# Decoder layer: constant loads moved to the start on the Activation queue, packed coefficient and bias inputs, and cross-chunk butterfly steps done a pair at a time

A Trainium2 kernel in Tile, reviewed for correctness before it was run.

## The reference

~~~python
import numpy as np
import jax
import jax.numpy as jnp
def _softmax(x, axis=-1):
    return jax.nn.softmax(x, axis=axis)
def _gelu(x):
    return jax.nn.gelu(x, approximate=True)
def _silu(x):
    return jax.nn.silu(x)
def _sigmoid(x):
    return jax.nn.sigmoid(x)
def _layernorm(x, axis=-1, eps=1e-05):
    m = jnp.mean(x, axis=axis, keepdims=True)
    v = jnp.var(x, axis=axis, keepdims=True)
    return (x - m) / jnp.sqrt(v + eps)
def _scatter_add(tgt, idx, src, axis=0):
    return tgt.at[idx].add(src)
def _segment_sum(src, seg, n):
    return jax.ops.segment_sum(src, seg, n)
kernel_name = 'mk_seq_postln_d1_jaxref_r4_9f0d09'
def setup_inputs(seed: int=0):
    np.random.seed(seed)
    _w = jnp.asarray
    def _L0_attn_setup():
        import jax, jax.numpy as jnp
        import numpy as np
        NUM_HEADS = 16
        LORA_SCALE = 32.0 / 8.0
        ROPE_BASE = 10000.0
        def make_sincos(seq_len, dim):
            pos = jnp.arange(seq_len, dtype=jnp.float32)
            i = jnp.arange(0, dim, 2, dtype=jnp.float32) / dim
            theta = pos[:, None] / ROPE_BASE ** i[None, :]
            return (jnp.sin(theta), jnp.cos(theta))
        def apply_rope(x, sin, cos):
            x_even = x[..., 0::2]
            x_odd = x[..., 1::2]
            rot_even = x_even * cos - x_odd * sin
            rot_odd = x_even * sin + x_odd * cos
            return jnp.stack([rot_even, rot_odd], axis=-1).reshape(x.shape)
        key = jax.random.key(seed)
        ks = jax.random.split(key, 9)
        B, T, D, R = (4, 512, 256, 8)
        s = 1.0 / np.sqrt(D)
        return {'query': jax.random.normal(ks[0], (B, T, D), dtype=jnp.float32), 'wq': jax.random.normal(ks[1], (D, D), dtype=jnp.float32) * s, 'wk': jax.random.normal(ks[2], (D, D), dtype=jnp.float32) * s, 'wv': jax.random.normal(ks[3], (D, D), dtype=jnp.float32) * s, 'wo': jax.random.normal(ks[4], (D, D), dtype=jnp.float32) * s, 'Aq': jax.random.normal(ks[5], (D, R), dtype=jnp.float32) * s, 'Bq': jax.random.normal(ks[6], (R, D), dtype=jnp.float32) * 0.01, 'Av': jax.random.normal(ks[7], (D, R), dtype=jnp.float32) * s, 'Bv': jax.random.normal(ks[8], (R, D), dtype=jnp.float32) * 0.01}
    _L0_attn_in = _L0_attn_setup()
    def _L0_ffn_setup():
        import jax, jax.numpy as jnp
        import numpy as np
        D_MODEL = 256
        EXPANSION = 4
        D_HIDDEN = D_MODEL * EXPANSION
        NUM_STAGES = int(np.log2(D_HIDDEN))
        def butterfly(y, weights, dim):
            lead = y.shape[:-1]
            for stage in range(weights.shape[0]):
                s = 2 ** stage
                nb = dim // (2 * s)
                yr = y.reshape(*lead, nb, 2, s)
                a = yr[..., 0, :]
                b = yr[..., 1, :]
                w = weights[stage].reshape(nb, s, 2, 2)
                na = w[..., 0, 0] * a + w[..., 0, 1] * b
                nb2 = w[..., 1, 0] * a + w[..., 1, 1] * b
                y = jnp.stack([na, nb2], axis=-2).reshape(*lead, dim)
            return y
        key = jax.random.key(seed)
        ks = jax.random.split(key, 6)
        B, S = (4, 512)
        x = jax.random.normal(ks[0], (B, S, D_MODEL), jnp.float32)
        W_exp = jax.random.normal(ks[1], (D_MODEL, D_HIDDEN), jnp.float32) * 0.02
        b_exp = jnp.zeros((D_HIDDEN,), jnp.float32)
        up_weights = jax.random.normal(ks[2], (NUM_STAGES, D_HIDDEN // 2, 2, 2), jnp.float32) * 0.02
        up_bias = jnp.zeros((D_HIDDEN,), jnp.float32)
        down_weights = jax.random.normal(ks[3], (NUM_STAGES, D_HIDDEN // 2, 2, 2), jnp.float32) * 0.02
        W_con = jax.random.normal(ks[4], (D_HIDDEN, D_MODEL), jnp.float32) * 0.02
        b_con = jnp.zeros((D_MODEL,), jnp.float32)
        down_bias = jnp.zeros((D_MODEL,), jnp.float32)
        return dict(x=x, W_exp=W_exp, b_exp=b_exp, up_weights=up_weights, up_bias=up_bias, down_weights=down_weights, W_con=W_con, b_con=b_con, down_bias=down_bias)
    _L0_ffn_in = _L0_ffn_setup()
    _d = {'L0_attn_query': _L0_attn_in['query'], 'L0_attn_wq': _L0_attn_in['wq'], 'L0_attn_wk': _L0_attn_in['wk'], 'L0_attn_wv': _L0_attn_in['wv'], 'L0_attn_wo': _L0_attn_in['wo'], 'L0_attn_Aq': _L0_attn_in['Aq'], 'L0_attn_Bq': _L0_attn_in['Bq'], 'L0_attn_Av': _L0_attn_in['Av'], 'L0_attn_Bv': _L0_attn_in['Bv'], 'L0_ffn_W_exp': _L0_ffn_in['W_exp'], 'L0_ffn_b_exp': _L0_ffn_in['b_exp'], 'L0_ffn_up_weights': _L0_ffn_in['up_weights'], 'L0_ffn_up_bias': _L0_ffn_in['up_bias'], 'L0_ffn_down_weights': _L0_ffn_in['down_weights'], 'L0_ffn_W_con': _L0_ffn_in['W_con'], 'L0_ffn_b_con': _L0_ffn_in['b_con'], 'L0_ffn_down_bias': _L0_ffn_in['down_bias']}
    _x0 = _d['L0_attn_query']
    _d['L0_attn_query'] = jax.random.normal(jax.random.fold_in(jax.random.key(seed), 1), (16, 512, 256), dtype=_x0.dtype)
    del _x0
    return _d
def reference(L0_attn_query, L0_attn_wq, L0_attn_wk, L0_attn_wv, L0_attn_wo, L0_attn_Aq, L0_attn_Bq, L0_attn_Av, L0_attn_Bv, L0_ffn_W_exp, L0_ffn_b_exp, L0_ffn_up_weights, L0_ffn_up_bias, L0_ffn_down_weights, L0_ffn_W_con, L0_ffn_b_con, L0_ffn_down_bias):
    def _L0_attn_ref(query, wq, wk, wv, wo, Aq, Bq, Av, Bv):
        import jax, jax.numpy as jnp
        import numpy as np
        NUM_HEADS = 16
        LORA_SCALE = 32.0 / 8.0
        ROPE_BASE = 10000.0
        def make_sincos(seq_len, dim):
            pos = jnp.arange(seq_len, dtype=jnp.float32)
            i = jnp.arange(0, dim, 2, dtype=jnp.float32) / dim
            theta = pos[:, None] / ROPE_BASE ** i[None, :]
            return (jnp.sin(theta), jnp.cos(theta))
        def apply_rope(x, sin, cos):
            x_even = x[..., 0::2]
            x_odd = x[..., 1::2]
            rot_even = x_even * cos - x_odd * sin
            rot_odd = x_even * sin + x_odd * cos
            return jnp.stack([rot_even, rot_odd], axis=-1).reshape(x.shape)
        B, T, D = query.shape
        H = NUM_HEADS
        dh = D // H
        q = query @ wq + query @ Aq @ Bq * LORA_SCALE
        k = query @ wk
        v = query @ wv + query @ Av @ Bv * LORA_SCALE
        def split(x):
            return x.reshape(B, T, H, dh).transpose(0, 2, 1, 3)
        q, k, v = (split(q), split(k), split(v))
        sin, cos = make_sincos(T, dh)
        q = apply_rope(q, sin, cos)
        k = apply_rope(k, sin, cos)
        scores = jnp.einsum('bhqd,bhkd->bhqk', q, k) / jnp.sqrt(jnp.float32(dh))
        causal = jnp.triu(jnp.ones((T, T), dtype=bool), k=1)
        scores = jnp.where(causal[None, None], jnp.float32(-1000000000.0), scores)
        attn = jax.nn.softmax(scores, axis=-1)
        out = jnp.einsum('bhqk,bhkd->bhqd', attn, v)
        out = out.transpose(0, 2, 1, 3).reshape(B, T, D)
        return out @ wo
    def _L0_ffn_ref(x, W_exp, b_exp, up_weights, up_bias, down_weights, W_con, b_con, down_bias):
        import jax, jax.numpy as jnp
        import numpy as np
        D_MODEL = 256
        EXPANSION = 4
        D_HIDDEN = D_MODEL * EXPANSION
        NUM_STAGES = int(np.log2(D_HIDDEN))
        def butterfly(y, weights, dim):
            lead = y.shape[:-1]
            for stage in range(weights.shape[0]):
                s = 2 ** stage
                nb = dim // (2 * s)
                yr = y.reshape(*lead, nb, 2, s)
                a = yr[..., 0, :]
                b = yr[..., 1, :]
                w = weights[stage].reshape(nb, s, 2, 2)
                na = w[..., 0, 0] * a + w[..., 0, 1] * b
                nb2 = w[..., 1, 0] * a + w[..., 1, 1] * b
                y = jnp.stack([na, nb2], axis=-2).reshape(*lead, dim)
            return y
        h = jnp.einsum('bsd,dh->bsh', x, W_exp) + b_exp
        h = butterfly(h, up_weights, D_HIDDEN)
        h = jax.nn.gelu(h + up_bias, approximate=False)
        h = butterfly(h, down_weights, D_HIDDEN)
        y = jnp.einsum('bsh,hd->bsd', h, W_con) + b_con
        return y + down_bias
    x = L0_attn_query
    x = _layernorm(x + _L0_attn_ref(x, L0_attn_wq, L0_attn_wk, L0_attn_wv, L0_attn_wo, L0_attn_Aq, L0_attn_Bq, L0_attn_Av, L0_attn_Bv), axis=-1)
    x = _layernorm(x + _L0_ffn_ref(x, L0_ffn_W_exp, L0_ffn_b_exp, L0_ffn_up_weights, L0_ffn_up_bias, L0_ffn_down_weights, L0_ffn_W_con, L0_ffn_b_con, L0_ffn_down_bias), axis=-1)
    return x
_drawn_inputs = setup_inputs
def setup_inputs(seed=0):
    import zlib
    import numpy as np
    out = dict(_drawn_inputs(seed))
    spreads = {'L0_ffn_b_exp': (0.0, 0.1),
     'L0_ffn_up_bias': (0.0, 0.1),
     'L0_ffn_b_con': (0.0, 0.1),
     'L0_ffn_down_bias': (0.0, 0.1)}
    factors = {'L0_attn_Aq': 3.421, 'L0_attn_Bq': 3.472, 'L0_attn_Av': 3.265, 'L0_attn_Bv': 3.17}
    for name, (base, spread) in spreads.items():
        noise = np.random.default_rng([zlib.crc32(name.encode()), seed]).standard_normal(out[name].shape)
        drawn = base * np.exp(spread * noise) if base else spread * noise
        out[name] = jnp.asarray(drawn.astype(out[name].dtype))
    for name, factor in factors.items():
        out[name] = (out[name] * factor).astype(out[name].dtype)
    return out
~~~

## The kernel before

This version read memory that it had not written, or went out of bounds:

~~~text
RuntimeError: Attempt to read data for sbuf tensor wdn_109 (id: 17) accessed memory that's uninitialized
~~~

~~~python
from collections import deque
from contextlib import ExitStack
import numpy as np
import concourse.bass as bass
import concourse.tile as tile
from concourse import mybir
from concourse.masks import make_identity
from concourse._compat import with_exitstack
F32 = mybir.dt.float32
BF16 = mybir.dt.bfloat16
AF = mybir.ActivationFunctionType
ALU = mybir.AluOpType
PSUM = bass.MemoryType.PSUM
P = 128
NH = 16
DH = 16
HG = 32
NG = P // HG
NS = 10
NSP = 7
LN_EPS = 1e-5
MASKED = -float(2**30)
HUGE = 3.0e38
LORA_SCALE = 32.0 / 8.0
QK_SCALE = 1.0 / DH**0.5
BEHIND = 3
@with_exitstack
def decoder_layer(
    ctx: ExitStack,
    tc: tile.TileContext,
    x: bass.AP,
    xT: bass.AP,
    wq: bass.AP,
    wk: bass.AP,
    wv: bass.AP,
    wo: bass.AP,
    lora_in: bass.AP,
    wexpT: bass.AP,
    coef_up: bass.AP,
    coef_dn: bass.AP,
    up_bias: bass.AP,
    wcon: bass.AP,
    b_con: bass.AP,
    down_bias: bass.AP,
    rope: bass.AP,
    stages: bass.AP,
    out: bass.AP,
):
    nc = tc.nc
    B, T, D = x.shape
    NT = T // P
    NC = D // P
    DHID = wcon.shape[0]
    NHC = DHID // P
    DA = D + 1
    NQ = NC * 2
    const = ctx.enter_context(tc.tile_pool(name="const", bufs=1))
    small = ctx.enter_context(tc.tile_pool(name="small", bufs=2))
    ring2 = ctx.enter_context(tc.tile_pool(name="ring2", bufs=2))
    zpool = ctx.enter_context(tc.tile_pool(name="z", bufs=3))
    ppool = ctx.enter_context(tc.tile_pool(name="probs", bufs=3))
    hpool = ctx.enter_context(tc.tile_pool(name="hid", bufs=1))
    ps_w = ctx.enter_context(tc.tile_pool(name="ps_w", bufs=3, space=PSUM))
    ps_a = ctx.enter_context(tc.tile_pool(name="ps_a", bufs=1, space=PSUM))
    ps_b = ctx.enter_context(tc.tile_pool(name="ps_b", bufs=1, space=PSUM))
    ps_pv = ctx.enter_context(tc.tile_pool(name="ps_pv", bufs=1, space=PSUM))
    def bank(name, shape):
        return ps_w.tile(shape, F32, tag="w", name=name)
    wqk = const.tile([P, NC, 2 * D], F32, name="wqk")
    wv_sb = const.tile([P, NC, D], F32, name="wv_sb")
    wo_sb = const.tile([P, NC, D], F32, name="wo_sb")
    rope_sb = const.tile([P, 2, T], F32, name="rope_sb")
    lora = const.tile([8, 4, D], F32, name="lora")
    nc.scalar.dma_start(wqk[:, :, 0:D], wq.rearrange("(c p) e -> p c e", p=P))
    nc.sync.dma_start(lora, lora_in)
    xTs, zs = {}, {}
    def load_xT(b):
        xTs[b] = ring2.tile([P, NC, T], F32, tag="xT", name=f"xT_{b}")
        nc.sync.dma_start(xTs[b], xT[b].rearrange("(c p) t -> p c t", p=P))
    def load_x(b):
        zs[b] = zpool.tile([P, NT, D], F32, tag="z", name=f"z_{b}")
        nc.sync.dma_start(zs[b], x[b].rearrange("(t p) d -> p t d", p=P))
    load_xT(0)
    nc.scalar.dma_start(wqk[:, :, D : 2 * D], wk.rearrange("(c p) e -> p c e", p=P))
    nc.scalar.dma_start(wv_sb, wv.rearrange("(c p) e -> p c e", p=P))
    nc.sync.dma_start(rope_sb, rope)
    early = hpool.tile([P, NHC * T], F32, tag="h", name="early")
    ya = early[:, 0 : NHC * DA].rearrange("p (c d) -> p c d", d=DA)
    stage_bufs = {}
    def load_stages(pair):
        for i in range(2):
            side, c = divmod(2 * pair + i, NHC)
            if pair % 2 == 0:
                buf = small.tile([P, NSP, P], F32, tag="stg", name=f"stg_{side}_{c}")
            else:
                at = NHC * DA + i * NSP * P
                buf = early[:, at : at + NSP * P].rearrange("p (n q) -> p n q", q=P)
            nc.sync.dma_start(buf, stages[:, side, c])
            stage_bufs[side, c] = buf
    load_stages(0)
    nc.scalar.dma_start(ya, wexpT.rearrange("(c p) d -> p c d", p=P))
    load_stages(1)
    coefs = const.tile([P, 2, NS - NSP, NHC, 2], F32, name="coefs")
    ubias = const.tile([P, NHC], F32, name="ubias")
    wdn = const.tile([P, NHC, D], F32, name="wdn")
    bias2 = const.tile([P, 2, D], F32, name="bias2")
    def load_rest():
        nc.sync.dma_start(coefs[:, 0], coef_up)
        nc.sync.dma_start(coefs[:, 1], coef_dn)
        nc.sync.dma_start(ubias, up_bias)
        nc.sync.dma_start(wdn, wcon.rearrange("(c p) d -> p c d", p=P))
        nc.sync.dma_start(wo_sb, wo.rearrange("(c p) e -> p c e", p=P))
        nc.sync.dma_start(bias2[:, 0, :], b_con.partition_broadcast(P))
        nc.sync.dma_start(bias2[:, 1, :], down_bias.partition_broadcast(P))
    yb = const.tile([P, NHC, DA], F32, name="yb")
    wup = yb.rearrange("p c d -> p (c d)")[:, 0 : NC * DHID].rearrange(
        "p (c e) -> p c e", c=NC
    )
    hbias = const.tile([P, NHC], F32, name="hbias")
    causal = const.tile([P, T], F32, name="causal")
    nc.vector.memset(causal, 0.0)
    nc.gpsimd.affine_select(
        out=causal[:, T - P : T],
        in_=causal[:, T - P : T],
        pattern=[[-1, P]],
        compare_op=ALU.is_ge,
        fill=MASKED,
        base=0,
        channel_multiplier=1,
    )
    junk = const.tile([P, T], BF16, name="junk")
    ones_row = const.tile([NG, T], F32, name="ones_row")
    nc.vector.memset(ones_row, 1.0)
    zero_row = const.tile([NG, T], F32, name="zero_row")
    nc.vector.memset(zero_row, 0.0)
    ident = const.tile([P, P], F32, name="ident")
    make_identity(nc, ident)
    power = const.tile([P, NT], F32, name="power")
    nc.gpsimd.memset(power, -0.5)
    for n, w_sb in ((0, wqk), (2, wv_sb)):
        for c in range(NC):
            pl = bank(f"pl_{n}_{c}", [P, D])
            nc.tensor.matmul(
                pl, lora[:, n, c * P : (c + 1) * P], lora[:, n + 1, :], start=True, stop=True
            )
            nc.vector.scalar_tensor_tensor(
                w_sb[:, c, 0:D], pl, LORA_SCALE, w_sb[:, c, 0:D], ALU.mult, ALU.add
            )
    NR = 3
    qz, kz, vaugs, mxs = [], [], [], []
    for r in range(NR):
        qz.append([const.tile([P, 2, T], F32, name=f"qz{r}_{c}") for c in range(NC)])
        kz.append([const.tile([P, 2, T], F32, name=f"kz{r}_{c}") for c in range(NC)])
    for r in range(2):
        vaugs.append(const.tile([P, NT, NH, HG], F32, name=f"vaug{r}"))
    for c in range(NC):
        mxs.append(const.tile([P, NT, P], F32, name=f"mx{c}"))
    def slots(ap, first, count):
        return ap.rearrange("(g i) t -> g i t", i=HG)[:, first : first + count, :]
    def prepare_kz(r, engine):
        for c in range(NC):
            engine.memset(kz[r][c][:, 1, :], 0.0)
            nc.sync.dma_start(
                slots(kz[r][c][:, 1, :], 0, 1), ones_row.rearrange("g (o t) -> g o t", o=1)
            )
    def prepare_mx(c):
        nc.gpsimd.memset(mxs[c], 0.0)
    def prepare_vaug(r):
        nc.gpsimd.memset(vaugs[r][:, :, :, DH:HG], 1.0)
    prepare_kz(0, nc.gpsimd)
    def within_chunk(side, c, y, dst, cols):
        parts = {}
        def begin():
            parts["s"] = stage_bufs[side, c]
            parts["t"] = parts["s"][:, 0, :]
        def multiply(n):
            pb = bank(f"pb_{side}_{c}_{n}", [P, P])
            nc.tensor.matmul(pb, parts["s"][:, n, :], parts["t"], start=True, stop=True)
            t = small.tile([P, P], F32, tag="prod", name=f"prod_{side}_{c}_{n}", bufs=4)
            nc.scalar.copy(t, pb)
            parts["t"] = t
        def apply():
            pb = bank(f"pa_{side}_{c}", [P, cols])
            nc.tensor.matmul(pb, parts["t"], y[:, c, :], start=True, stop=True)
            nc.scalar.copy(dst[:, c, :], pb)
        def idle():
            pass
        yield begin, lambda: multiply(1)
        for n in range(2, NSP):
            yield idle, lambda n=n: multiply(n)
        yield idle, apply
    def in_turn(*tasks):
        return [t for several in zip(*tasks) for t in several]
    def across_chunks(side, s, c, y, cols):
        other = c ^ (1 << (s - NSP))
        parts = {}
        def begin():
            t = small.tile([P, cols], F32, tag="cross", name=f"cross_{side}_{s}_{c}", bufs=3)
            nc.scalar.activation(
                t, y[:, other, :], AF.Identity, scale=coefs[:, side, s - NSP, c, 1:2]
            )
            parts["t"] = t
        def rest():
            nc.vector.scalar_tensor_tensor(
                y[:, c, :], y[:, c, :], coefs[:, side, s - NSP, c, 0:1], parts["t"],
                ALU.mult, ALU.add,
            )
        return begin, rest
    def all_across(side, y, cols):
        stages = range(NSP, NS) if side == 0 else range(NS - 1, NSP - 1, -1)
        for s in stages:
            bit = 1 << (s - NSP)
            for c in range(NHC):
                if not c & bit:
                    yield across_chunks(side, s, c, y, cols)
                    yield across_chunks(side, s, c | bit, y, cols)
    def mixed(one, two):
        one, two = list(one), list(two)
        keyed = [((i + 0.5) / len(q), n, t) for n, q in enumerate((one, two)) for i, t in enumerate(q)]
        return [t for _, _, t in sorted(keyed, key=lambda k: k[:2])]
    def up_done(d, half):
        pt = bank(f"ptw_{d}_{half}", [P, 4, P])
        for n in range(4):
            nc.tensor.transpose(pt[:, n, :], ya[:, 4 * half + n, d * P : (d + 1) * P], ident)
        nc.vector.tensor_copy(
            wup[:, d, half * 4 * P : (half + 1) * 4 * P],
            pt.rearrange("p n q -> p (n q)"),
        )
    def idle():
        pass
    def all_within(side, y, cols):
        for pair in range(NHC // 2):
            yield from in_turn(
                *(within_chunk(side, c, y, y, cols) for c in (2 * pair, 2 * pair + 1))
            )
            if 4 * side + pair + 2 < NHC:
                yield idle, lambda n=4 * side + pair + 2: load_stages(n)
    def fold_end():
        yield from all_across(0, ya, DA)
        yield idle, lambda: nc.vector.tensor_add(
            hbias, ya[:, :, D : D + 1].rearrange("p c o -> p (c o)"), ubias
        )
        for d in range(NC):
            for half in range(2):
                yield idle, lambda d=d, half=half: up_done(d, half)
        yield idle, lambda: nc.vector.tensor_add(
            bias2[:, 0, :], bias2[:, 0, :], bias2[:, 1, :]
        )
    def fold_tasks():
        first = mixed(all_within(0, ya, DA), all_across(1, wdn, D))
        return first, mixed(all_within(1, wdn, D), fold_end())
    def project(b, side, c):
        pq = bank(f"pqk_{b}_{side}_{c}", [P, T])
        e = side * D + c * P
        for d in range(NC):
            nc.tensor.matmul(
                pq, wqk[:, d, e : e + P], xTs[b][:, d, :], start=(d == 0), stop=(d == NC - 1)
            )
        own = (qz, kz)[side][b % NR][c][:, 0, :]
        if side == 0:
            nc.vector.tensor_scalar(own, pq, QK_SCALE, None, ALU.mult)
        elif b == 0:
            nc.scalar.copy(own, pq)
        else:
            nc.vector.tensor_copy(own, pq)
        swap = ring2.tile([P, T], F32, tag="swap", name=f"swap_{b}_{side}_{c}", bufs=4)
        for e in range(2):
            nc.sync.dma_start(
                swap.rearrange("(i two) t -> i two t", two=2)[:, e, :],
                own.rearrange("(i two) t -> i two t", two=2)[:, 1 - e, :],
            )
        return swap
    def turn(b, side, c, step):
        swap = state["pr", b, side, c]
        z = (qz, kz)[side][b % NR][c]
        engine = nc.vector if b == 0 and side == 0 else nc.gpsimd
        if step == 0:
            engine.tensor_tensor(z[:, 0, :], z[:, 0, :], rope_sb[:, 0, :], ALU.mult)
            return
        if step == 1:
            engine.tensor_tensor(swap, swap, rope_sb[:, 1, :], ALU.mult)
            return
        engine.tensor_tensor(z[:, 0, :], z[:, 0, :], swap, ALU.add)
        if side == 0:
            nc.sync.dma_start(z[:, 1, :], z[:, 0, :])
            nc.sync.dma_start(
                slots(z[:, 1, :], 0, 1), zero_row.rearrange("g (o t) -> g o t", o=1)
            )
        else:
            for g in range(NG):
                odd = slice(HG * g + DH, HG * (g + 1))
                nc.sync.dma_start(z[odd, 1, :], z[odd, 0, :])
            nc.sync.dma_start(
                slots(z[:, 0, :], DH, 1), ones_row.rearrange("g (o t) -> g o t", o=1)
            )
    def project_v(b, t):
        pv = bank(f"pvv_{b}_{t}", [P, D])
        for d in range(NC):
            nc.tensor.matmul(
                pv,
                xTs[b][:, d, t * P : (t + 1) * P],
                wv_sb[:, d, :],
                start=(d == 0),
                stop=(d == NC - 1),
            )
        nc.scalar.copy(vaugs[b % 2][:, t, :, 0:DH], pv.rearrange("p (h i) -> p h i", i=DH))
    def largest(b, c, par, t, pair, other=0):
        n = (t + 1) * P
        pool, tag = (ps_b, "b") if other else (ps_a, "a")
        ps = pool.tile([P, 2, T], F32, tag=tag, name=f"pm_{b}_{c}_{par}_{t}_{pair}")
        q, k = qz[b % NR][c], kz[b % NR][c]
        mms = []
        for i in range(2):
            g = 2 * pair + i
            rows = slice(HG * g, HG * g + (HG if par else DH))
            mms.append(
                lambda i=i, rows=rows: nc.tensor.matmul(
                    ps[:, i, 0:n],
                    q[rows, par, t * P : n],
                    k[rows, par, 0:n],
                    start=True,
                    stop=True,
                )
            )
        def after():
            for i in range(2):
                g = 2 * pair + i
                col = HG * g + (0 if par else DH)
                nc.vector.tensor_tensor_reduce(
                    out=junk[:, 0:n],
                    in0=ps[:, i, 0:n],
                    in1=causal[:, T - n : T],
                    scale=-1.0,
                    scalar=HUGE,
                    op0=ALU.add,
                    op1=ALU.min,
                    accum_out=mxs[c][:, t, col : col + 1],
                )
        return mms, after
    def place_largest(b, c):
        pt = bank(f"ptm_{b}_{c}", [P, NT, P])
        for t in range(NT):
            nc.tensor.transpose(pt[:, t, :], mxs[c][:, t, :], ident)
        mT = ring2.tile([P, T], F32, tag="mT", name=f"mT_{b}_{c}", bufs=1)
        nc.scalar.copy(mT, pt.rearrange("p t q -> p (t q)"))
        q = qz[b % NR][c]
        nc.sync.dma_start(slots(q[:, 0, :], DH, 1), slots(mT, DH, 1))
        nc.sync.dma_start(slots(q[:, 1, :], 0, 1), slots(mT, 0, 1))
    state = {}
    def weights(b, c, par, k, pair, other=0):
        n = T - k * P
        pool, tag = (ps_a, "a") if other else (ps_b, "b")
        ps = pool.tile([P, 2, T], F32, tag=tag, name=f"pe_{b}_{c}_{par}_{k}_{pair}")
        qt, kt = qz[b % NR][c], kz[b % NR][c]
        if pair == 0:
            state["pT"] = ppool.tile([P, NG, T], F32, tag="pT", name=f"pT_{b}_{c}_{par}_{k}")
        pT = state["pT"]
        mms = []
        for i in range(2):
            g = 2 * pair + i
            rows = slice(HG * g, HG * g + (HG if par else DH + 1))
            mms.append(
                lambda i=i, rows=rows: nc.tensor.matmul(
                    ps[:, i, 0:n],
                    kt[rows, par, k * P : (k + 1) * P],
                    qt[rows, par, k * P : T],
                    start=True,
                    stop=True,
                )
            )
        def after():
            nc.scalar.activation(
                pT[:, 2 * pair : 2 * pair + 2, 0:n], ps[:, :, 0:n], AF.Exp
            )
            nc.gpsimd.affine_select(
                out=pT[:, 2 * pair : 2 * pair + 2, 0:P],
                in_=pT[:, 2 * pair : 2 * pair + 2, 0:P],
                pattern=[[0, 2], [1, P]],
                compare_op=ALU.is_ge,
                fill=0.0,
                base=0,
                channel_multiplier=-1,
            )
        return mms, after, pT
    def weigh(b, c, par, k, pT):
        if k == 0:
            state["po"] = ps_pv.tile([P, T], F32, tag="pv", name=f"po_{b}_{c}_{par}")
        po = state["po"]
        n = T - k * P
        for g in range(NG):
            h = 2 * NG * c + 2 * g + par
            nc.tensor.matmul(
                po[HG * g : HG * (g + 1), k * P : T],
                vaugs[b % 2][:, k, h, :],
                pT[:, g, 0:n],
                start=(k == 0),
                stop=(k == NT - 1),
            )
        if k == NT - 1:
            normalize_heads(b, c, par, po)
    def normalize_heads(b, c, par, po):
        if (c, par) == (0, 0):
            state["o", b] = ring2.tile([P, NT, NH, DH], F32, tag="o", name=f"o_{b}", bufs=1)
        oT = ring2.tile([P, T], F32, tag="oT", name=f"oT_{b}_{c}_{par}")
        nc.scalar.copy(oT, po)
        state["back", b, c, par] = oT
    def turn_back(b, c, par):
        oT = state.pop(("back", b, c, par))
        pt = bank(f"pto_{b}_{c}_{par}", [P, NT, P])
        for t in range(NT):
            nc.tensor.transpose(pt[:, t, :], oT[:, t * P : (t + 1) * P], ident)
        heads = pt.rearrange("p t (g i) -> p t g i", i=HG)
        rec = small.tile([P, NT, NG, 1], F32, tag="rec", name=f"rec_{b}_{c}_{par}")
        nc.vector.reciprocal(rec, heads[:, :, :, DH : DH + 1])
        o = state["o", b].rearrange("p t (c g two) i -> p t c g two i", c=NC, two=2)
        nc.vector.tensor_tensor(
            o[:, :, c, :, par, :],
            heads[:, :, :, 0:DH],
            rec.to_broadcast([P, NT, NG, DH]),
            ALU.mult,
        )
    def turn_heads(b, t):
        of = state["o", b][:, t, :, :].rearrange("p h i -> p (h i)")
        pc = bank(f"ptc_{b}_{t}", [P, NC, P])
        for c in range(NC):
            nc.tensor.transpose(pc[:, c, :], of[:, c * P : (c + 1) * P], ident)
        ocT = small.tile([P, NC, P], F32, tag="ocT", name=f"ocT_{b}_{t}", bufs=3)
        if b + 1 < B:
            nc.scalar.copy(ocT, pc)
        else:
            nc.vector.tensor_copy(ocT, pc)
        state["ocT", b, t] = ocT
    def project_out(b, t):
        ocT = state.pop(("ocT", b, t))
        pw = bank(f"pwo_{b}_{t}", [P, D])
        for c in range(NC):
            nc.tensor.matmul(
                pw, ocT[:, c, :], wo_sb[:, c, :], start=(c == 0), stop=(c == NC - 1)
            )
        z = zs[b]
        nc.vector.tensor_add(z[:, t, :], pw, z[:, t, :])
        stats_of(1, b, t)
    def stats_of(which, b, t):
        if t == 0:
            state["stats", which, b] = small.tile(
                [P, NT, 2], F32, tag=f"stats{which}", name=f"stats{which}_{b}"
            )
        bn = small.tile([P, nc.vector.BN_STATS_DIM], F32, tag="bn", name=f"bn{which}_{b}_{t}")
        nc.vector.bn_stats(bn, zs[b][:, t, :])
        nc.vector.bn_aggr(state["stats", which, b][:, t, :], bn)
    def spread(which, b, t0=0, t1=NT):
        stats = state["stats", which, b]
        if t0 == 0:
            state["norm", which, b] = small.tile(
                [P, 3, NT], F32, tag="norm", name=f"norm{which}_{b}"
            )
        norm = state["norm", which, b]
        ts = slice(t0, t1)
        nc.vector.tensor_scalar(norm[:, 0, ts], stats[:, ts, 1], LN_EPS, None, ALU.add)
        nc.gpsimd.tensor_tensor(norm[:, 1, ts], norm[:, 0, ts], power[:, ts], ALU.pow)
    def centre(which, b, t0=0, t1=NT):
        stats, norm = state["stats", which, b], state["norm", which, b]
        ts = slice(t0, t1)
        nc.vector.scalar_tensor_tensor(
            norm[:, 2, ts], stats[:, ts, 0], -1.0, norm[:, 1, ts], ALU.mult, ALU.mult
        )
        for t in range(t0, t1):
            nc.scalar.activation(
                zs[b][:, t, :],
                zs[b][:, t, :],
                AF.Identity,
                bias=norm[:, 2, t : t + 1],
                scale=norm[:, 1, t : t + 1],
            )
    def turn_x1(b, c):
        if c == 0:
            state["x1T", b] = ring2.tile([P, NC, T], F32, tag="x1T", name=f"x1T_{b}", bufs=1)
        pt = bank(f"pt1_{b}_{c}", [P, NT, P])
        for t in range(NT):
            nc.tensor.transpose(pt[:, t, :], zs[b][:, t, c * P : (c + 1) * P], ident)
        nc.vector.tensor_copy(
            state["x1T", b][:, c, :], pt.rearrange("p t q -> p (t q)")
        )
        if c == NC - 1:
            nc.gpsimd.tensor_tensor(
                zs[b],
                zs[b],
                bias2[:, 0:1, :].to_broadcast([P, NT, D]),
                ALU.add,
            )
    def hidden(b, hc):
        if hc == 0:
            state["h", b] = hpool.tile([P, NHC, T], F32, tag="h", name=f"h_{b}")
        ph = bank(f"ph_{b}_{hc}", [P, T])
        for c in range(NC):
            nc.tensor.matmul(
                ph,
                wup[:, c, hc * P : (hc + 1) * P],
                state["x1T", b][:, c, :],
                start=(c == 0),
                stop=(c == NC - 1),
            )
        h = state["h", b][:, hc, :]
        if b + 1 == B:
            nc.scalar.activation(h, ph, AF.Gelu, bias=hbias[:, hc : hc + 1])
        elif hc % 2 == 0:
            nc.vector.tensor_copy(h, ph)
        else:
            nc.scalar.copy(h, ph)
    def gelus(b):
        h = state["h", b]
        for hc in range(NHC):
            nc.scalar.activation(
                h[:, hc, :], h[:, hc, :], AF.Gelu, bias=hbias[:, hc : hc + 1]
            )
    def contract(b, t, half):
        if half == 0:
            state["py"] = bank(f"py_{b}_{t}", [P, D])
        py = state["py"]
        for hc in range(half * NHC // 2, (half + 1) * NHC // 2):
            nc.tensor.matmul(
                py,
                state["h", b][:, hc, t * P : (t + 1) * P],
                wdn[:, hc, :],
                start=(hc == 0),
                stop=(hc == NHC - 1),
            )
        if half == 1:
            nc.vector.tensor_add(zs[b][:, t, :], py, zs[b][:, t, :])
            stats_of(2, b, t)
    def store(b):
        nc.sync.dma_start(out[b].rearrange("(t p) d -> p t d", p=P), zs[b])
    def finish_tile(b, t):
        spread(2, b, t, t + 1)
        centre(2, b, t, t + 1)
        nc.sync.dma_start(out[b, t * P : (t + 1) * P, :], zs[b][:, t, :])
    per = 2 * NT * NQ
    behind = 2 * NT * BEHIND
    end = B * per + behind
    last = end + 8
    head = 2
    others = {s: [] for s in range(-head, last)}
    holes = {}
    chains = [(c, side) for c in range(NC) for side in range(2)]
    def add(s, f, *args):
        others[s].append(lambda: f(*args))
    def start_projection(b, side, c):
        state["pr", b, side, c] = project(b, side, c)
    for c, side in chains:
        start_projection(0, side, c)
    for c, side in chains:
        for step in range(3):
            add(2 if c and side == 0 else c - head, turn, 0, side, c, step)
    for t in range(NT):
        add(-head + t // 2, project_v, 0, t)
    add(-1, load_rest)
    for r in range(1, NR):
        add(r, prepare_kz, r, nc.gpsimd)
    for i in range(2):
        add(4 + i, prepare_mx, i)
        add(6 + i, prepare_vaug, i)
    for b in range(B):
        s = b * per
        if b > 0:
            for t, at in enumerate((0, 0, 1, 17)):
                add(s + at, project_v, b, t)
        if b + 1 < B:
            add(s, load_xT, b + 1)
            holes.setdefault(s + 10, [])
            for i, (c, side) in enumerate(chains):
                holes[s + 10].append(
                    lambda b=b, side=side, c=c: start_projection(b + 1, side, c)
                )
                for step in range(3):
                    add(s + 11 + 3 * i + step, turn, b + 1, side, c, step)
        add(s + 8, load_x, b)
        add(s + 17, place_largest, b, 0)
        add(s + 33, place_largest, b, 1)
        for n, at in enumerate((35, 43, 54, 59)):
            add(s + at if s + at < end else end + 1, turn_back, b, n // 2, n % 2)
        if b + 1 < B:
            for t in range(NT):
                add(s + (60, 60, 60, 61)[t], turn_heads, b, t)
                add(s + (61, 62, 63, 63)[t], project_out, b, t)
            add(s + 63, spread, 1, b)
            add(s + 64, centre, 1, b)
            for c in range(NC):
                add(s + 66, turn_x1, b, c)
        if b + 2 < B:
            for hc in range(NHC):
                add(s + 67 + hc, hidden, b, hc)
            holes.setdefault(s + 74, []).insert(0, lambda b=b: gelus(b))
            for t in range(NT):
                for half in range(2):
                    at = (76, 78, 80, 82, 84, 88, 89, 90)[2 * t + half]
                    add(s + at, contract, b, t, half)
            add(s + 90, spread, 2, b)
            add(s + 91, centre, 2, b)
            add(s + 91, store, b)
    y, z = B - 2, B - 1
    for hc in range(NHC):
        add(B * per + 3 + 5 * hc // 2, hidden, y, hc)
    add(end + 1, gelus, y)
    for t in range(NT):
        add(end + 2 if t < 3 else end + 3, turn_heads, z, t)
        add(end + 3, project_out, z, t)
    add(end + 3, spread, 1, z)
    add(end + 3, centre, 1, z)
    for t in range(NT):
        for half in range(2):
            add(end + 4, contract, y, t, half)
    add(end + 4, spread, 2, y)
    for c in range(NC):
        add(end + 5, turn_x1, z, c)
    for hc in range(NHC):
        add(end + 5, hidden, z, hc)
    add(end + 6, centre, 2, y)
    add(end + 6, store, y)
    for t in range(NT):
        for half in range(2):
            add(end + 7, contract, z, t, half)
        add(end + 7, finish_tile, z, t)
    first, second = fold_tasks()
    fold = first + second
    tasks_at = {s: 5 * (s + head + 1) for s in range(-head, 0)}
    for s in range(behind):
        tasks_at[s] = 5 * head + (len(first) - 5 * head) * (s + 1) // behind
    weight = [(5, 3, 4, 1, 3, 1, 2, 1)[s % 8] for s in range(behind, 2 * per)]
    for s in range(behind, 2 * per):
        done = sum(weight[: s - behind + 1])
        tasks_at[s] = len(first) + -(-len(second) * done // sum(weight))
    ahead = 0
    given = 0
    due = deque()
    for s in range(-head, last):
        first, second = [], []
        m, e = s, s - behind
        has_m, has_e = 0 <= m < B * per, 0 <= e < B * per
        for halves in ((0, 1) if has_m != has_e else (0,)):
            if has_m != has_e and s % 2:
                break
            if has_e:
                n, u = divmod(e, 2 * NT)
                b, c, par = n // NQ, n % NQ // 2, n % 2
                k, pair = u // 2, (u + halves) % 2
                mms, after, pT = weights(b, c, par, k, pair, halves)
                first += mms
                second.append(after)
                if pair == 1:
                    due.append((s, (b, c, par, k, pT)))
            if has_m:
                n, u = divmod(m, 2 * NT)
                b, c, par = n // NQ, n % NQ // 2, n % 2
                k, pair = u // 2, (u + halves) % 2
                mms, after = largest(b, c, par, NT - 1 - k, 1 - pair, halves)
                first += mms
                second.append(after)
        for f in first + second:
            f()
        while due and due[0][0] + 2 <= s:
            weigh(*due.popleft()[1])
        for f in others[s]:
            f()
        for f in holes.get(s, ()):
            f()
        to = tasks_at.get(s, len(fold))
        while given < min(to, len(fold)):
            while ahead < min(given + 3, len(fold)):
                fold[ahead][0]()
                ahead += 1
            fold[given][1]()
            given += 1
def butterfly_coefficients(w, transposed):
    n = 2 * w.shape[1]
    laid = []
    for s in range(NSP, w.shape[0]):
        bit, pair = pairs_of(n, s)
        other = w[s, pair, 1 - bit, bit] if transposed else w[s, pair, bit, 1 - bit]
        laid.append(np.stack([w[s, pair, bit, bit], other], axis=-1))
    laid = np.stack(laid).reshape(-1, n // P, P, 2)
    return np.ascontiguousarray(laid.transpose(2, 0, 1, 3))
def pairs_of(n, s):
    unit = np.arange(n)
    stride = 1 << s
    return (unit >> s) & 1, (unit // (2 * stride)) * stride + unit % stride
def stage_matrices(w, transposed):
    n = 2 * w.shape[1]
    unit = np.arange(n)
    order = range(NSP) if transposed else range(NSP - 1, -1, -1)
    laid = np.zeros((P, n // P, NSP, P), np.float32)
    for place, s in enumerate(order):
        bit, pair = pairs_of(n, s)
        row, chunk = unit % P, unit // P
        partner = row ^ (1 << s)
        straight = transposed if place == 0 else not transposed
        laid[row, chunk, place, row] = w[s, pair, bit, bit]
        if straight:
            laid[row, chunk, place, partner] = w[s, pair, bit, 1 - bit]
        else:
            laid[partner, chunk, place, row] = w[s, pair, bit, 1 - bit]
    return laid
def rope_table(length):
    i = np.arange(0, DH, 2, dtype=np.float32) / np.float32(DH)
    theta = np.arange(length, dtype=np.float32)[:, None] / np.float32(10000.0) ** i[None, :]
    cos, sin = np.cos(theta), np.sin(theta)
    table = np.stack([np.stack([cos, cos], -1), np.stack([-sin, sin], -1)], axis=1)
    table = table.reshape(length, 2, DH).astype(np.float32).transpose(2, 1, 0)
    return np.tile(table, (P // DH, 1, 1))
def kernel(**inputs):
    import concourse.bacc as bacc
    from concourse.bass_utils import run_bass_kernel_spmd
    given = {k: np.asarray(v) for k, v in inputs.items()}
    attn = {k[len("L0_attn_") :]: v for k, v in given.items() if k.startswith("L0_attn_")}
    ffn = {k[len("L0_ffn_") :]: v for k, v in given.items() if k.startswith("L0_ffn_")}
    x = attn["query"]
    feeds = {
        "x": x,
        "xT": x.transpose(0, 2, 1),
        "wq": attn["wq"],
        "wk": attn["wk"],
        "wv": attn["wv"],
        "wo": attn["wo"],
        "lora": np.stack([attn["Aq"].T, attn["Bq"], attn["Av"].T, attn["Bv"]], axis=1),
        "wexpT": np.concatenate([ffn["W_exp"].T, ffn["b_exp"][:, None]], axis=1),
        "coef_up": butterfly_coefficients(ffn["up_weights"], False),
        "coef_dn": butterfly_coefficients(ffn["down_weights"], True),
        "up_bias": ffn["up_bias"].reshape(-1, P).T,
        "wcon": ffn["W_con"],
        "b_con": ffn["b_con"],
        "down_bias": ffn["down_bias"],
        "rope": rope_table(x.shape[1]),
        "stages": np.stack(
            [stage_matrices(ffn["up_weights"], False), stage_matrices(ffn["down_weights"], True)],
            axis=1,
        ),
    }
    nc = bacc.Bacc("TRN2", target_bir_lowering=False, num_devices=1)
    arrays, args = {}, []
    for name, a in feeds.items():
        a = np.ascontiguousarray(a)
        arrays[f"in_{name}"] = a
        args.append(
            nc.dram_tensor(
                f"in_{name}", a.shape, mybir.dt.from_np(a.dtype), kind="ExternalInput"
            ).ap()
        )
    out = nc.dram_tensor("out_y", x.shape, F32, kind="ExternalOutput").ap()
    E = mybir.EngineType
    with tile.TileContext(nc) as tc, tc.manual_schedule(
        engines={E.PE, E.DVE, E.Activation, E.Pool, E.SP}
    ):
        decoder_layer(tc, *args, out)
    r = run_bass_kernel_spmd(nc, [arrays], core_ids=[0])
    return r.results[0]["out_y"]
~~~

## The change

The weight-folding work starts before the main loop, so its inputs are now loaded up front from the Activation queue rather than by a later `load_rest`. The two coefficient arrays become one `coef` input and the two biases one `biases` input, which saves DMAs. Each cross-chunk butterfly step now handles both chunks of a pair in one task: both scaled partners are taken first, then both chunks are updated in place.

~~~diff
--- before.py
+++ after.py
@@ -35,14 +35,12 @@
     wv: bass.AP,
     wo: bass.AP,
     lora_in: bass.AP,
     wexpT: bass.AP,
-    coef_up: bass.AP,
-    coef_dn: bass.AP,
+    coef: bass.AP,
     up_bias: bass.AP,
     wcon: bass.AP,
-    b_con: bass.AP,
-    down_bias: bass.AP,
+    biases: bass.AP,
     rope: bass.AP,
     stages: bass.AP,
     out: bass.AP,
 ):
@@ -86,33 +84,30 @@
     nc.sync.dma_start(rope_sb, rope)
     early = hpool.tile([P, NHC * T], F32, tag="h", name="early")
     ya = early[:, 0 : NHC * DA].rearrange("p (c d) -> p c d", d=DA)
     stage_bufs = {}
-    def load_stages(pair):
+    def load_stages(pair, engine=nc.sync):
         for i in range(2):
             side, c = divmod(2 * pair + i, NHC)
             if pair % 2 == 0:
                 buf = small.tile([P, NSP, P], F32, tag="stg", name=f"stg_{side}_{c}")
             else:
                 at = NHC * DA + i * NSP * P
                 buf = early[:, at : at + NSP * P].rearrange("p (n q) -> p n q", q=P)
-            nc.sync.dma_start(buf, stages[:, side, c])
+            engine.dma_start(buf, stages[:, side, c])
             stage_bufs[side, c] = buf
-    load_stages(0)
+    load_stages(0, nc.scalar)
     nc.scalar.dma_start(ya, wexpT.rearrange("(c p) d -> p c d", p=P))
-    load_stages(1)
     coefs = const.tile([P, 2, NS - NSP, NHC, 2], F32, name="coefs")
     ubias = const.tile([P, NHC], F32, name="ubias")
     wdn = const.tile([P, NHC, D], F32, name="wdn")
     bias2 = const.tile([P, 2, D], F32, name="bias2")
-    def load_rest():
-        nc.sync.dma_start(coefs[:, 0], coef_up)
-        nc.sync.dma_start(coefs[:, 1], coef_dn)
-        nc.sync.dma_start(ubias, up_bias)
-        nc.sync.dma_start(wdn, wcon.rearrange("(c p) d -> p c d", p=P))
-        nc.sync.dma_start(wo_sb, wo.rearrange("(c p) e -> p c e", p=P))
-        nc.sync.dma_start(bias2[:, 0, :], b_con.partition_broadcast(P))
-        nc.sync.dma_start(bias2[:, 1, :], down_bias.partition_broadcast(P))
+    nc.scalar.dma_start(coefs, coef)
+    nc.scalar.dma_start(wdn, wcon.rearrange("(c p) d -> p c d", p=P))
+    load_stages(1, nc.scalar)
+    nc.scalar.dma_start(ubias, up_bias)
+    nc.scalar.dma_start(wo_sb, wo.rearrange("(c p) e -> p c e", p=P))
+    nc.scalar.dma_start(bias2, biases.partition_broadcast(P))
     yb = const.tile([P, NHC, DA], F32, name="yb")
     wup = yb.rearrange("p c d -> p (c d)")[:, 0 : NC * DHID].rearrange(
         "p (c e) -> p c e", c=NC
     )
@@ -191,30 +186,30 @@
         yield idle, apply
     def in_turn(*tasks):
         return [t for several in zip(*tasks) for t in several]
     def across_chunks(side, s, c, y, cols):
-        other = c ^ (1 << (s - NSP))
+        pair = (c, c ^ (1 << (s - NSP)))
         parts = {}
         def begin():
-            t = small.tile([P, cols], F32, tag="cross", name=f"cross_{side}_{s}_{c}", bufs=3)
-            nc.scalar.activation(
-                t, y[:, other, :], AF.Identity, scale=coefs[:, side, s - NSP, c, 1:2]
-            )
-            parts["t"] = t
+            for one, other in (pair, pair[::-1]):
+                t = small.tile([P, cols], F32, tag="cross", name=f"x_{side}_{s}_{one}", bufs=4)
+                nc.scalar.activation(
+                    t, y[:, other, :], AF.Identity, scale=coefs[:, side, s - NSP, one, 1:2]
+                )
+                parts[one] = t
         def rest():
-            nc.vector.scalar_tensor_tensor(
-                y[:, c, :], y[:, c, :], coefs[:, side, s - NSP, c, 0:1], parts["t"],
-                ALU.mult, ALU.add,
-            )
+            for one in pair:
+                nc.vector.scalar_tensor_tensor(
+                    y[:, one, :], y[:, one, :], coefs[:, side, s - NSP, one, 0:1], parts[one],
+                    ALU.mult, ALU.add,
+                )
         return begin, rest
     def all_across(side, y, cols):
         stages = range(NSP, NS) if side == 0 else range(NS - 1, NSP - 1, -1)
         for s in stages:
-            bit = 1 << (s - NSP)
             for c in range(NHC):
-                if not c & bit:
+                if not c & (1 << (s - NSP)):
                     yield across_chunks(side, s, c, y, cols)
-                    yield across_chunks(side, s, c | bit, y, cols)
     def mixed(one, two):
         one, two = list(one), list(two)
         keyed = [((i + 0.5) / len(q), n, t) for n, q in enumerate((one, two)) for i, t in enumerate(q)]
         return [t for _, _, t in sorted(keyed, key=lambda k: k[:2])]
@@ -552,9 +547,8 @@
         for step in range(3):
             add(2 if c and side == 0 else c - head, turn, 0, side, c, step)
     for t in range(NT):
         add(-head + t // 2, project_v, 0, t)
-    add(-1, load_rest)
     for r in range(1, NR):
         add(r, prepare_kz, r, nc.gpsimd)
     for i in range(2):
         add(4 + i, prepare_mx, i)
@@ -721,14 +715,18 @@
         "wv": attn["wv"],
         "wo": attn["wo"],
         "lora": np.stack([attn["Aq"].T, attn["Bq"], attn["Av"].T, attn["Bv"]], axis=1),
         "wexpT": np.concatenate([ffn["W_exp"].T, ffn["b_exp"][:, None]], axis=1),
-        "coef_up": butterfly_coefficients(ffn["up_weights"], False),
-        "coef_dn": butterfly_coefficients(ffn["down_weights"], True),
+        "coef": np.stack(
+            [
+                butterfly_coefficients(ffn["up_weights"], False),
+                butterfly_coefficients(ffn["down_weights"], True),
+            ],
+            axis=1,
+        ),
         "up_bias": ffn["up_bias"].reshape(-1, P).T,
         "wcon": ffn["W_con"],
-        "b_con": ffn["b_con"],
-        "down_bias": ffn["down_bias"],
+        "biases": np.stack([ffn["b_con"], ffn["down_bias"]]),
         "rope": rope_table(x.shape[1]),
         "stages": np.stack(
             [stage_matrices(ffn["up_weights"], False), stage_matrices(ffn["down_weights"], True)],
             axis=1,
~~~

## The check

The check is the build for the chip, then a run in the instruction-level simulator with its race detector on. The run must end, and the outputs must be finite and agree with the reference within bounds. The ways it can end:

A. it passes
B. a data race: two accesses to the same memory (SBUF, PSUM or DRAM) that nothing orders, a PSUM bank conflict among them
C. a semaphore race: a wait that different increments can meet, or an increment or clear that is not ordered with a wait and can change what the wait sees
D. deadlock or hang: instructions wait on each other for ever, whether the build finds the cycle, the simulator stops, or the run times out
E. NaN or inf turns up in an output or on the way
F. wrong values: finite, but they differ from the reference by more than the check allows
G. a read of memory that was never written or still holds another tile's data, or an access out of bounds
H. the build refuses the kernel: no space, an operand or instruction that the hardware rules do not allow, or a check of the builder such as low-precision accumulation
I. the chip stops the program with an error

## The review, before the run

**The earlier fault.** `fold_tasks` mixes `all_across(1, wdn, D)` into the first list, and five tasks run at step -2. The old `load_rest` ran at step -1, after the first reads of `wdn`. Now `nc.scalar.dma_start(coefs, coef)` and the `wdn` load stand before any fold task in program order, so Tile sees the write first. `ubias`, `wo_sb` and `bias2` are also written before their readers. Closed.

**Layouts.** `butterfly_coefficients` gives [128, 3, 8, 2]. Stacking on axis 1 gives [128, 2, 3, 8, 2], which is the shape of `coefs`. `biases` is [2, 256] and broadcasts to `bias2` [128, 2, 256]. The order of `feeds` matches the new signature. Safe, with a small doubt over `partition_broadcast` on a two-dimensional source.

**Pipelining of begin and rest.** `ahead < min(given + 3, ...)` lets the begin of task j run before the rests of j-1 and j-2, so a task whose begin reads another task's result must come at least three places after it.
- The first list has 60 within tasks and 12 across tasks, so 4 to 6 within tasks separate two across tasks.
- The second list has 58 within tasks and 18 others, so at least 3 separate them.
- The tightest dependence is (4,6) to (0,4) on `ya` in the second list, two across tasks apart, which is about 8 places. Safe.
- Both partners are read in `begin` before either chunk is overwritten in `rest`, so the arithmetic is right.

**Slots in program order.**
- `cross` holds two tiles per task and at most one across task is open, so 4 slots do not deadlock.
- `stg` has 2 slots, and `load_stages(2)` follows the applies of pair 0.
- `prod` needs 2 of 4.
- `early` shares its slot with `h_0`. The fold ends by step 63 and `hidden(0, 0)` comes at 67.

**PSUM.** 3 + 2 + 2 + 1 = 8 banks, unchanged.

**Races.** The moved DMAs are plain tile writes that Tile orders. The odd stage buffers in `early` start at element 2056 and end at 3848 of 4096, disjoint from `ya`.

**SBUF space.** This is the place to trust least. The change raises `cross` from `bufs=3` to `bufs=4`. Its largest tile is 257 fp32, or 1028 bytes, padded to 1056. All pools stay open together. Bytes per partition:
- `const`: 112,640. `qz` and `kz` are 24,576 each, `vaug` 16,384, `yb` 8,224, `wdn` 8,192. `wqk`, `rope_sb`, `lora` and the `mx` pair are 4,096 each. `wv_sb`, `wo_sb`, `bias2`, `causal`, `ones_row` and `zero_row` are 2,048 each. `junk` is 1,024, and `ident`, `coefs`, `ubias`, `hbias` and `power` make up 992.
- `small`: 7,168 `stg` + 2,048 `prod` + 4,224 `cross` + 3,072 `ocT` + 448 for the rest = 16,960.
- `ring2`: 8,192 `xT` + 8,192 `swap` + 2,048 `mT` + 4,096 `o` + 4,096 `oT` + 4,096 `x1T` = 30,720.
- `z` 12,288, `probs` 24,576, `hid` 16,384.

The total is 213,568. The Trainium skill's SBUF page gives 224 KiB active per partition, less 16 KiB of DMA-descriptor scratch. That leaves about 208 KiB, or 212,992 bytes, so the new version is 576 bytes over. Dropping every padding byte still leaves 213,392, which is 400 over.

The old version summed to 212,512 and fitted with 480 bytes to spare, which agrees with it having built and reached the simulator. Nothing in the change gives memory back: `coefs` and `bias2` keep their sizes, and only the DRAM inputs were merged. Small tiles such as `lora` on 8 partitions and `ones_row` on 4 still cost their full row bytes.

The remaining doubt is whether the allocator's real limit is a little above 208 KiB. The sharing of `early` with `h` suggests a design already at its limit.

Chances: A 0.25, B 0.03, C 0.01, D 0.04, E 0.01, F 0.03, G 0.03, H 0.59, I 0.01.

Forecast: H

## The result

The version was refused by the build.

~~~text
ValueError: Not enough space for pool "hid" with 16 kb per partition, max_allocated=0 in MemoryType.SB. There was 15.28125 kb per partition left
  Pool allocated at kernel.py:60
  line 750, in kernel: decoder_layer(tc, *args, out)
~~~

## The repair

A later version passed the same check. Against the failing version:

~~~diff
--- before.py
+++ after.py
@@ -124,9 +124,9 @@
         channel_multiplier=1,
     )
     junk = const.tile([P, T], BF16, name="junk")
-    ones_row = const.tile([NG, T], F32, name="ones_row")
+    fixed = const.tile([HG + NG, T], F32, name="fixed")
+    ones_row, zero_row = fixed[0:NG, :], fixed[HG : HG + NG, :]
     nc.vector.memset(ones_row, 1.0)
-    zero_row = const.tile([NG, T], F32, name="zero_row")
     nc.vector.memset(zero_row, 0.0)
     ident = const.tile([P, P], F32, name="ident")
     make_identity(nc, ident)
~~~

## Why

**The fault.** The build ran out of SBUF. The line that caused it is in `across_chunks`:

`t = small.tile([P, cols], F32, tag="cross", name=f"x_{side}_{s}_{one}", bufs=4)`

The version before had `bufs=3` for the same tag. The largest `cross` tile is 257 fp32 columns, because `DA = D + 1`. That is 1,028 bytes, or 1,056 when padded to a multiple of 32. The fourth slot therefore adds 1,056 bytes per partition to pool `small`.

**The arithmetic.** The message says that `hid` needs 16 kb and that 15.28125 kb was left. That is 16,384 bytes against 15,648, a shortfall of 736 bytes. Without the fourth slot, 15,648 + 1,056 = 16,704 bytes would have been left, and `hid` would have fitted with 320 to spare. This agrees with the version before, which built and reached the simulator.

Nothing else in the change alters SBUF. `coefs` and `bias2` keep their shapes. Merging `coef_up` with `coef_dn`, and `b_con` with `down_bias`, changes only DRAM inputs and the number of DMAs. Moving the loads to `nc.scalar` changes their order and queue, not their size.

**Why the message names `hid`.** It is the last SBUF pool opened in `decoder_layer`. The other five, summed from their shapes, come to 197,184 bytes, and the space left fits all five having been placed first. The pool that grew is `small`; `hid` is only the one that no longer fitted.

**The repair.** It replaces two tiles by one:

`fixed = const.tile([HG + NG, T], F32, name="fixed")`
`ones_row, zero_row = fixed[0:NG, :], fixed[HG : HG + NG, :]`

A tile of 4 partitions still costs its row bytes on every partition, so `ones_row` and `zero_row` cost 2,048 bytes each. Side by side in partitions 0–3 and 32–35 of one tile, they cost 2,048 bytes together. That frees 2,048 bytes, covers the 736 missing, and leaves about 1,312.

This is a real cure: memory is returned and no check is loosened. The two rows lie on disjoint partitions, each has its own `memset`, and the other code shown uses them only as DMA sources. The fourth `cross` slot stays. No line of the repair is unrelated.

The repaired version passed with the early loads and the paired tasks untouched, so those parts of the change did not stand in the way of passing this check.

**A smaller alternative, not run.** Going back to `bufs=3` would remove the whole increase. By task order at most one cross-chunk task is open at a time, and it holds two tiles, so three slots should suffice in code order. Whether it would pass, or slow the pipeline, is not shown.

**Not settled.** If the room is 208 KiB, the message implies 197,344 bytes already taken, 160 more than the shapes in the code add up to. The evidence does not say whether those are allocations outside this code, a tile whose size is not visible (`BN_STATS_DIM` is not printed), or a slightly lower limit. Nor does it show why 32 was chosen for the second row's first partition, or whether 4 would have been accepted.

## On a chip

The build refused the kernel, so no program existed that could do harm on a chip. The limit is not a quirk of the checker: the SBUF page of the Trainium skill gives 224 KiB active per partition less 16 KiB of descriptor scratch. What would happen if the tiles were laid out past that limit is not shown.

## The review in hindsight

The review was right. The deciding step was to single out that the change "raises `cross` from `bufs=3` to `bufs=4`", then add up every open pool and observe that "Nothing in the change gives memory back". It also compared the result with the old total, which fitted narrowly, so the verdict rested on a difference as well as on an absolute sum.

The absolute figure was off by 160 bytes. The review forecast an overrun of 576 bytes, and the tool's numbers give 736. It gave the old version 480 bytes to spare, and the message implies 320.

It kept 0.25 for a pass on the thought that the real limit might lie "a little above 208 KiB". The room found lay the other way. It had no means of seeing those 160 bytes in the code, and they did not change the outcome.

It could have gone one step further. Its own finding that "at most one across task is open", holding two tiles, already suggested that the fourth slot was not needed for correctness.

## What to carry to other kernels

When a change raises `bufs` for a tag, multiply the largest padded tile of that tag by the extra slots and compare the result with the room the old version had left. The pool named in an out-of-space message may only be the last one placed, so look for the pool that grew. Tiles with few partitions pay their full row bytes on all partitions; putting two of them on different partitions of one tile gives memory back, as the passing version did here with two tiles that are DMA sources after their memsets. Before doing so, check that no Vector instruction takes both as SBUF inputs, since those should start in the same 32-partition quadrant.
